# A change to a kernel

A Trainium2 kernel in raw Bass. Each change is traced through the code before it is run; then its result is given, and at the end why.

## The inputs

From the reference program:

~~~python
kernel_name = 'mk_early_fusion_d4_tok_img768_r4_2c52f2'
~~~

The reference program's inputs, by name, type and shape:

~~~text
x: float32 [16, 3, 84, 84]
txt: float32 [16, 77, 192]
L0_tok_conv_w: float32 [192, 3, 16, 16]
L0_tok_conv_b: float32 [192]
L0_tok_pos_table: float32 [1024, 192]
L0_attn_W_qkv: float32 [576, 192]
L0_attn_b_qkv: float32 [576]
L0_ffn_ln1_g: float32 [192]
L0_ffn_ln1_b: float32 [192]
L0_ffn_qkv_w: float32 [192, 576]
L0_ffn_qkv_b: float32 [576]
L0_ffn_proj_w: float32 [192, 192]
L0_ffn_proj_b: float32 [192]
L0_ffn_ln2_g: float32 [192]
L0_ffn_ln2_b: float32 [192]
L0_ffn_gate_w: float32 [192, 8]
L0_ffn_w1: float32 [8, 192, 768]
L0_ffn_b1: float32 [8, 768]
L0_ffn_w2: float32 [8, 768, 192]
L0_ffn_b2: float32 [8, 192]
L1_attn_qkv_w: float32 [576, 192]
L1_attn_qkv_b: float32 [576]
L1_attn_ln_g: float32 [192]
L1_attn_ln_b: float32 [192]
L1_ffn_ln_gamma: float32 [192]
L1_ffn_ln_beta: float32 [192]
L1_ffn_router_w: float32 [192, 8]
L1_ffn_w1: float32 [8, 192, 768]
L1_ffn_w2: float32 [8, 768, 192]
L2_attn_W_q_lin: float32 [192, 192]
L2_attn_b_q_lin: float32 [192]
L2_attn_W_k_lin: float32 [192, 192]
L2_attn_b_k_lin: float32 [192]
L2_attn_W_v_lin: float32 [192, 192]
L2_attn_b_v_lin: float32 [192]
L2_attn_W_q_loc: float32 [192, 192]
L2_attn_b_q_loc: float32 [192]
L2_attn_W_k_loc: float32 [192, 192]
L2_attn_b_k_loc: float32 [192]
L2_attn_W_v_loc: float32 [192, 192]
L2_attn_b_v_loc: float32 [192]
L2_attn_W_out: float32 [192, 192]
L2_attn_b_out: float32 [192]
L2_attn_W_g1: float32 [576, 192]
L2_attn_b_g1: float32 [192]
L2_attn_W_g2: float32 [192, 192]
L2_attn_b_g2: float32 [192]
L2_attn_gamma1: float32 [192]
L2_attn_beta1: float32 [192]
L2_ffn_P: float32 [8, 192, 16]
L2_ffn_C: float32 [8, 64, 16]
L2_ffn_W1: float32 [8, 64, 16, 32]
L2_ffn_b1: float32 [8, 64, 32]
L2_ffn_W2: float32 [8, 64, 32, 16]
L2_ffn_b2: float32 [8, 64, 16]
L2_ffn_G1: float32 [128, 64]
L2_ffn_g1b: float32 [64]
L2_ffn_G2: float32 [64, 192]
L2_ffn_g2b: float32 [192]
L3_attn_w_attn: float32 [192, 576]
L3_attn_w_proj: float32 [192, 192]
L3_attn_b_proj: float32 [192]
L3_ffn_gate_weight: float32 [16, 192]
L3_ffn_Wg: float32 [16, 768, 192]
L3_ffn_Wu: float32 [16, 768, 192]
L3_ffn_Wd: float32 [16, 192, 768]
L3_ffn_Ws_g: float32 [384, 192]
L3_ffn_Ws_u: float32 [384, 192]
L3_ffn_Ws_d: float32 [192, 384]
~~~

## The kernel

This version passes the check below. Parts that the changes do not touch are left out, as marked.

~~~python
from contextlib import ExitStack
import concourse.bass as bass
from concourse import mybir
B = 16
L = 102
NP = 25
D = 192
C = 2
K = D // C
H = 12
HD = D // H
RG = 4
HT = H // RG
HP = 32
T = B * L
CONV_K = 6
GB = 4
G = B // GB
NG = GB * L
PADS = 6
EPS = 1e-5
E01 = 8
F = 768
FM = F // 128
NS = 8
NR = 16
NM = 64
KEEP = 4
MT = NM // 4
PAIRS = ((1, 1), (1, 2), (2, 1), (2, 2), (1, 3), (3, 1), (2, 3), (3, 2))
HALF = B // 2
E3 = 16
CAP = T * 2 // E3
ROUNDS = -(-CAP // 8)
# ... lines 35 to 39 left out
TILES = (2 * T + E01 * 127) // 128
# ... lines 41 to 45 left out
AX = mybir.AxisListType
# ... lines 47 to 72 left out
    at, where = 0, {}
# ... lines 74 to 80 left out
    def at(self, name, groups=1):
        rows, start, cols = self.where[name]
        view = self.tile[0:rows, start:start + cols]
        return view if groups == 1 else view.rearrange("p (a n) -> p a n", a=groups)
class Steps:
    def __init__(self, eng, sem, before=0):
        self.eng, self.sem, self.before, self.n = eng, sem, before, 0
    def done(self, ins):
        ins.then_inc(self.sem, 1)
        self.n += 1
    def wait(self):
        self.eng.wait_ge(self.sem, self.before + self.n)
SEM_BANK = 72
def fill(pe, g, bank, n):
    halves = g["pack_const"][:, 0:256].bitcast(BF16)
    for _ in range(n):
        pe.matmul(bank, halves[:, 0:128], halves[:, :], start=True, stop=True)
# ... lines 98 to 109 left out
    def sb(self, name, shape, dt=F32):
        return self.stack.enter_context(self.nc.sbuf_tensor(f"{self.phase}_{name}", shape, dt))
# ... lines 112 to 127 left out
        ps = g["ps"]
# ... lines 129 to 167 left out
        self.stats = m.sb(name + "_stats", [L, 2, 6])
        self.moments = m.sb(name + "_moments", [L, 2, 2])
        self.shifted = m.sb(name + "_shifted", [L, 2])
        self.rstd = m.sb(name + "_rstd", [L, 2])
        self.pause = m.sb(name + "_pause", [1, 1])
        self.neg_half = g["const"].at("neg_half")
        self.var_ready, self.rstd_ready = m.sem(name + "_var_ready"), m.sem(name + "_rstd_ready")
# ... lines 175 to 190 left out
def retention(nc, g):
# ... lines 192 to 194 left out
    ps, h = g["ps"], g["h"]
    with ExitStack() as stack:
        m = Memory(nc, g, stack, "ret")
        stats = m.sb("stats", [L, GB, 6])
        moments = m.sb("moments", [L, 2, GB, 2])
        shifted = m.sb("shifted", [L, GB])
        rstd = m.sb("rstd", [L, GB])
        z = m.sb("z", [L, 2, GB, D])
        xT = m.sb("xT", [K, 2, C, GB, L])
# ... lines 204 to 208 left out
        var_ready, rstd_ready, z_ready = m.sem("var_ready"), m.sem("rstd_ready"), m.sem("z_ready")
        xT_ps, xT_ready, qk_ps, qk_ready = m.sem("xT_ps"), m.sem("xT_ready"), m.sem("qk_ps"), m.sem("qk_ready")
# ... lines 211 to 280 left out
        def _(act):
            def turned(q, a):
                act.wait_ge(xT_ps, 2 * q + a + 1)
                act.activation(xT[:, q % 2, :, 2 * a:2 * a + 2, :].rearrange("p c b n -> p c (b n)"),
                               pair_bank(0, K)[:, 0:C * 2 * L].rearrange("p (c n) -> p c n", c=C), ACT.Copy)\
                   .then_inc(xT_ready, 1)
# ... lines 287 to 303 left out
        def _(pool):
            for q in range(G):
                pool.wait_ge(var_ready, q + 1)
                pool.tensor_tensor(rstd[:, :], shifted[:, :], g["const"].at("neg_half16")[:, 0:GB], ALU.pow)\
                    .then_inc(rstd_ready, 1)
        @block.vector
        def _(dve):
            steps = Batch(dve, dve_steps)
            def normalise(q):
# ... lines 313 to 318 left out
                dve.tensor_scalar(shifted[:, :], moments[:, q % 2, :, 1], EPS, None, ALU.add).then_inc(var_ready, 1)
                dve.wait_ge(rstd_ready, q + 1)
                for b in range(GB):
                    dve.tensor_scalar(z[:, q % 2, b, :], h[:, GB * q + b, :], moments[:, q % 2, b, 0:1],
                                      rstd[:, b:b + 1], ALU.subtract, ALU.mult).then_inc(z_ready, 1)
            def add_up(q, a):
                dve.wait_ge(o_ps, 2 * q + a + 1)
                there = h[:, GB * q + 2 * a:GB * q + 2 * a + 2, :].rearrange("p b d -> p (b d)")
                dve.tensor_tensor(there, there, pair_bank(3, L)[:, 0:2 * D], ALU.add).then_inc(added, 1)
            def values_kept(q, a):
                dve.wait_ge(v_ps, 2 * q + a + 1)
                dve.tensor_tensor(v[:, 2 * a:2 * a + 2, :], pair_bank(1, L)[:, 0:2 * D].rearrange("p (b d) -> p b d", b=2),
                                  w.at("bv").unsqueeze(1).broadcast_to([L, 2, D]), ALU.add).then_inc(v_ready, 1)
            def decayed(q):
                dve.wait_ge(s_ps, q + 1)
                dve.tensor_tensor(sT[:, :, :], pair_bank(2, L)[:, 0:NG].rearrange("p (b n) -> p b n", b=GB),
                                  w.at("decay").unsqueeze(1).broadcast_to([L, GB, L]), ALU.mult).then_inc(s_ready, 1)
# ... lines 336 to 347 left out
def softmax_attention(nc, g, phase, residual, mask=None, conv=False, project=True, dram=None, experts=None,
# ... lines 349 to 352 left out
    ps, h, x = g["ps"], g["h"], g.get("x")
    two_norms = residual != "plain"
# ... lines 355 to 359 left out
    with ExitStack() as stack:
# ... lines 361 to 364 left out
        xT = m.sb("xT", [K, 2, C, L])
# ... lines 366 to 387 left out
        z_ready, xT_ps, xT_ready = m.sem("z_ready"), m.sem("xT_ps"), m.sem("xT_ready")
# ... lines 389 to 420 left out
        def _(pe):
            def transposes(n, j):
                pe.wait_ge(z_ready, 2 * n + j + 1)
# ... lines 424 to 427 left out
            def queries_and_keys(n, j):
                pe.wait_ge(xT_ready, 2 * n + j + 1)
# ... lines 430 to 445 left out
            def out_products(i, j):
                pe.wait_ge(oT_ready, 2 * i + j + 1)
                for c in range(C):
                    last = pe.matmul(y_at(j), oT[:, j, c, :], w.at("wo", C)[:, c, :],
                                     start=(c == 0), stop=(c == C - 1))
                last.then_inc(y_ps, 1)
# ... lines 452 to 516 left out
        def _(act):
            def xT_copies(n, j):
# ... lines 519 to 529 left out
                last.then_inc(xT_ready, 1)
# ... lines 531 to 600 left out
        def _(pool):
# ... lines 602 to 618 left out
            if keep:
                pool.wait_ge(raw_loaded, 16)
                for n in range(3):
# ... lines 622 to 624 left out
                    if n < 2:
                        pool.wait_ge(parts_ready, 2 * n + 1)
                        pool.tensor_tensor(raw, raw, parts[n], ALU.subtract).then_inc(parts_ready, 1)
# ... lines 628 to 639 left out
        def _(dve):
# ... lines 641 to 670 left out
            def end_last(n):
                for ins in (norm2 if two_norms else norm).apply(
                        dve, n, [(x if two_norms else h)[:, tile, :] for tile in pair(n)],
                        [z[:, j:j + 1, :] for j in range(2)]):
                    ins.then_inc(z_ready, 1)
# ... lines 676 to 720 left out
            def divide(i, j, steps):
# ... lines 722 to 727 left out
                dve.tensor_tensor(into.rearrange("p (r t n) -> p t r n", r=RG, t=HT), heads[:, :, :, 0:HD],
                                  sums.unsqueeze(3).broadcast_to([L, HT, RG, HD]), ALU.mult).then_inc(o_ready, 1)
            def add_up(i, j, steps):
                tile = ds(2 * i + j, 1)
                if project:
                    dve.wait_ge(y_ps, 2 * i + j + 1)
                    dve.tensor_tensor(y[:, j, :], y_at(j), w.at("bo"), ALU.add).then_inc(y_taken, 1)
                    dve.wait_ge(y_taken, freed + 2 * i + j + 1)
                    add = y[:, j:j + 1, :]
                else:
                    dve.wait_ge(o_ready, o_before + 2 * i + j + 1)
                    add = o[:, j:j + 1, :]
                if residual == "normed":
                    dve.tensor_tensor(x[:, tile, :], x[:, tile, :], add, ALU.add)
                else:
                    dve.tensor_tensor(h[:, tile, :], h[:, tile, :], add, ALU.add)
# ... lines 744 to 786 left out
def gated_fusion(nc, g):
    w = g["l2a"]
    ident = g["const"].at("ident")
    ps, h, x, xT, o = g["ps"], g["h"], g["x"], g["xT_all"], g["o_all"]
    with ExitStack() as stack:
# ... lines 792 to 801 left out
        gate = m.sb("gate", [L, GB, D])
# ... lines 803 to 813 left out
        fused_ready, fT_ps, fT_ready, y_ps, y_added = (
            m.sem("fused_ready"), m.sem("fT_ps"), m.sem("fT_ready"), m.sem("y_ps"), m.sem("y_added"))
# ... lines 816 to 824 left out
        def four(q):
            return slice(q * GB, (q + 1) * GB)
        @block.tensor
        def _(pe):
# ... lines 829 to 858 left out
            def mix_transposes(q):
                pe.wait_ge(lin_o_ready, q + 1)
                if q:
                    pe.wait_ge(y_added, q)
                for n in range(2):
                    for c in range(C):
                        for b in range(GB):
                            src = lin_o[:, q % 2, b, :] if n == 0 else o[:, q * GB + b, :]
                            last = pe.transpose(ps[0:K, 0, n * C + c, b * L:(b + 1) * L], src[:, c * K:(c + 1) * K],
                                                ident[0:L, 0:L])
                        last.then_inc(mixT_ps, 1)
# ... lines 870 to 877 left out
            def gate_products(q):
                pe.wait_ge(hid_ready, 2 * (q + 1))
                for b in range(GB):
                    for c in range(C):
                        last = pe.matmul(rows_at(0, 2, b), hidT[:, c, b * L:(b + 1) * L], w.at("wg2", C)[:, c, :],
                                         start=(c == 0), stop=(c == C - 1))
                last.then_inc(gate_ps, 1)
            def fused_transposes(q):
                pe.wait_ge(fused_ready, q + 1)
                for c in range(C):
                    for b in range(GB):
                        last = pe.transpose(ps[0:K, 0, c, b * L:(b + 1) * L], fused[:, b, c * K:(c + 1) * K],
                                            ident[0:L, 0:L])
                    last.then_inc(fT_ps, 1)
            def out_products(q):
                pe.wait_ge(fT_ready, 2 * (q + 1))
                for b in range(GB):
                    for c in range(C):
# ... lines 896 to 919 stand in the diff
                for n, bias in enumerate(("lin_bq", "lin_bk")):
                    for c in range(C):
                        act.wait_ge(lin_ps, 4 * q + n * C + c + 1)
# ... lines 923 to 935 left out
            def mix_copies(q):
                for n in range(2 * C):
                    act.wait_ge(mixT_ps, 4 * q + n + 1)
                    act.activation(mixT[:, n, :], ps[0:K, 0, n, 0:NG], ACT.Copy).then_inc(mixT_ready, 1)
# ... lines 940 to 944 left out
            def gate_sigmoids(q):
                act.wait_ge(gate_in, q + 1)
                act.activation(gate[:, :, :], gate[:, :, :], ACT.Sigmoid).then_inc(gate_open, 1)
            def fused_copies(q):
# ... lines 949 to 968 stand in the diff
        @block.vector
        def _(dve):
            steps = Batch(dve, dve_steps)
# ... lines 972 to 988 left out
            def lin_results(q):
                dve.wait_ge(lin_o_ps, q + 1)
                for n in range(2):
                    last = dve.tensor_scalar(lin_d[:, 2 * n:2 * n + 2].unsqueeze(2), pair_at(1, 0, n, D + 1)[:, :, D:D + 1],
# ... lines 993 to 998 left out
                    dve.wait_ge(mixT_ps, 4 * (q - 1))
                for n in range(2):
                    last = dve.tensor_tensor(lin_o[:, q % 2, 2 * n:2 * n + 2, :], pair_at(1, 0, n),
# ... lines 1002 to 1007 stand in the diff
                for n in range(2):
                    last = dve.tensor_tensor(gate[:, 2 * n:2 * n + 2, :], pair_at(0, 2, n),
                                             w.at("bg2").unsqueeze(1).broadcast_to([L, 2, D]), ALU.add)
                last.then_inc(gate_in, 1)
            def fuse(q):
                dve.wait_ge(gate_open, q + 1)
                steps.wait()
                steps.done(dve.tensor_tensor(diff[:, :, :], diff[:, :, :], gate[:, :, :], ALU.mult))
# ... lines 1016 to 1018 left out
                dve.tensor_tensor(fused[:, :, :], diff[:, :, :], o[:, four(q), :], ALU.add).then_inc(fused_ready, 1)
            def base(q):
                steps.done(dve.tensor_tensor(h[:, four(q), :], h[:, four(q), :], x[:, four(q), :], ALU.add))
                steps.wait()
                steps.done(dve.tensor_tensor(h[:, four(q), :], h[:, four(q), :],
                                             w.at("bo").unsqueeze(1).broadcast_to([L, GB, D]), ALU.add))
            def add_up(q):
                dve.wait_ge(y_ps, q + 1)
                steps.wait()
                for n in range(2):
                    pair = slice(q * GB + 2 * n, q * GB + 2 * n + 2)
# ... lines 1030 to 1051 stand in the diff
        g["o_all"] = stack.enter_context(nc.sbuf_tensor("o_all", [L, B, D], F32))
        softmax_attention(nc, g, "l2a", "keep", mask="band", project=False, dram=dram, experts="l1")
        gated_fusion(nc, g)
class Batch:
    def __init__(self, eng, sem):
        self.eng, self.sem, self.n = eng, sem, 0
    def done(self, ins):
        ins.then_inc(self.sem, 1)
        self.n += 1
    def wait(self):
        self.eng.wait_ge(self.sem, self.n)
def routed_experts(nc, g, dram, phase, pack, func, two_norms):
    w, const = g[pack], g["const"]
    ident, iota = const.at("ident"), const.at("iota")
    bias = "b2" in g["down_fields"][phase]
    ps, h, x = g["ps"], g["h"], g["x"]
    xs, ys = g["xs"], g["ys"]
    width = g["down_width"][phase]
    NE = B * E01
# ... lines 1071 to 1081 stand in the diff
        best = m.sb("best", [L, B, 8])
        place = m.sb("place", [L, B, 8], U32)
        placef = m.sb("placef", [L, B, 2])
# ... lines 1085 to 1088 left out
        picked = m.sb("picked", [L, B, 2, E01])
        both = m.sb("both", [L, B, E01])
        before = [m.sb(f"before{n}", [L, 8 + B, E01]) for n in range(2)]
        held = m.sb("held", [L, E01])
        enough = m.sb("enough", [L, E01, 13])
        tiles_of = [m.sb(f"tiles_of{n}", [L, 4 + E01]) for n in range(2)]
# ... lines 1095 to 1103 left out
        passed = m.sb("passed", [1, TILES, E01])
        ownerf = m.sb("ownerf", [1, TILES])
        owner = m.sb("owner", [1, TILES], mybir.dt.int32)
# ... lines 1107 to 1117 left out
        var_ready, rstd_ready = m.sem("var_ready"), m.sem("rstd_ready")
        z_ready, xT_ps, xT_ready = m.sem("z_ready"), m.sem("xT_ps"), m.sem("xT_ready")
        logits_ps, gap_ready, ratio_ready = m.sem("logits_ps"), m.sem("gap_ready"), m.sem("ratio_ready")
        both_ready, count_ps, slot_ready = m.sem("both_ready"), m.sem("count_ps"), m.sem("slot_ready")
        owner_ready = m.sem("owner_ready")
# ... lines 1123 to 1126 left out
        x_before = 16 * (TILES // 3) * earlier
# ... lines 1128 to 1132 left out
        block = stack.enter_context(nc.Block())
        def down_at(expert, name):
            start, cols = g["down_fields"][phase][name]
# ... lines 1136 to 1143 stand in the diff
            return ps[:, 0, 2 * (i % 2) + half, 0:3 * 128]
        def y_bank(i):
            return ps[:, 1, 2 + i % 2, 0:D]
        @block.sync
        def _(sp):
# ... lines 1149 to 1159 left out
            sp.wait_ge(z_ready, B)
            sp.dma_start(xs.rearrange("(b t) d -> t b d", b=B), z[:, 0:B, :]).then_inc(z_stored, 16)
            sp.wait_ge(owner_ready, 1)
            for i in range(3):
                load_up(i)
            for i in range(TILES):
                if i + 3 < TILES:
                    load_up(i + 3)
                if i:
                    store(i - 1)
            store(TILES - 1)
            for j in range(2):
# ... lines 1172 to 1180 stand in the diff
                if i >= 3:
                    pool.wait_ge(xtT_ps, i - 2)
                pool.indirect_dma_start(xt[:, i % 3, :], None, xs,
# ... lines 1184 to 1186 left out
        def _(pe):
# ... lines 1188 to 1207 left out
            def down_products(i, expert):
# ... lines 1209 to 1211 left out
                wd = down_at(expert, "w")
                for t in range(FM):
                    last = pe.matmul(y_bank(i), hidden[:, i % 2, t, :], wd[:, t * D:(t + 1) * D],
# ... lines 1215 to 1221 stand in the diff
                    pe.wait_ge(z_ready, q * GB + b + 1)
                    for c in range(C):
# ... lines 1224 to 1241 stand in the diff
            pe.matmul(ps[0:L, 1, 1, NE:2 * NE], const.at("earlier"), flat, start=True, stop=True)\
              .then_inc(count_ps, 1)
            pe.wait_ge(named_ready, 1)
            for n in range(2 * B):
                if n % 8 == 0:
                    pe.wait_ge(at_row_ready, n // 8 + 1)
                last = pe.matmul(ps[:, 1, 2, 0:2 * TILES], at_row[:, n, :],
# ... lines 1249 to 1252 left out
            pe.wait_ge(owner_ready, 1)
            pe.wait_ge(down_loaded, 16 * E01)
# ... lines 1255 to 1263 left out
        def _(act):
            for q in range(G):
# ... lines 1266 to 1269 left out
                last.then_inc(xT_ready, 1)
            act.wait_ge(gap_ready, 1)
            act.activation(ratio[:, :], gap[:, :], ACT.Exp).then_inc(ratio_ready, 1)
            if bias:
                act.wait_ge(owner_ready, 1)
                act.wait_ge(down_loaded, 16 * E01)
# ... lines 1276 to 1288 left out
                        last = act.activation(hidden[:, i % 2, 3 * half:3 * half + 3, :].rearrange("p t n -> p (t n)"),
                                              hid_bank(i, half), func)
                    last.then_inc(hid_ready, 1)
# ... lines 1292 to 1330 stand in the diff
            steps.done(dve.tensor_tensor(picked[:, :, :, :].rearrange("p b k e -> p (b k) e"),
                                         iota[:, 0:E01].unsqueeze(1).broadcast_to([L, 2 * B, E01]),
                                         placef[:, :, :].rearrange("p b k -> p (b k)").unsqueeze(2)
                                         .broadcast_to([L, 2 * B, E01]), ALU.is_equal))
# ... lines 1335 to 1353 left out
            steps.done(dve.tensor_tensor(enough[:, :, :], held[:, :].unsqueeze(2).broadcast_to([L, E01, 13]),
                                         iota[:, 0:13].unsqueeze(1).broadcast_to([L, E01, 13]), ALU.is_gt))
            steps.wait()
            steps.done(dve.tensor_reduce(tiles_of[0][:, 4:4 + E01], enough[:, :, :], AX.X, ALU.add))
            for n, far in enumerate((1, 2, 4)):
                steps.wait()
                steps.done(dve.tensor_tensor(tiles_of[(n + 1) % 2][:, 4:4 + E01], tiles_of[n % 2][:, 4:4 + E01],
                                             tiles_of[n % 2][:, 4 - far:4 + E01 - far], ALU.add))
            steps.wait()
            steps.done(dve.scalar_tensor_tensor(rank[:, :, :],
# ... lines 1364 to 1378 stand in the diff
            steps.wait()
            steps.done(dve.tensor_reduce(slotf[:, :, :].rearrange("p b k -> p (b k)"),
                                         where[:, :, :, :].rearrange("p b k e -> p (b k) e"), AX.X, ALU.add))
# ... lines 1382 to 1389 left out
            steps.done(dve.tensor_tensor(at_tile[:, :, :], iota[:, 0:TILES].unsqueeze(1).broadcast_to([L, 2 * B, TILES]),
                                         splitf[:, 0, :].unsqueeze(2).broadcast_to([L, 2 * B, TILES]), ALU.is_equal))
            steps.wait()
            dve.tensor_tensor(named[:, :, 0, :], at_tile[:, :, :],
                              const.at("sample").unsqueeze(2).broadcast_to([L, 2 * B, TILES]), ALU.mult)
            dve.tensor_scalar(named[:, :, 1, :], at_tile[:, :, :], const.at("token"), None, ALU.mult)\
               .then_inc(named_ready, 1)
            for n in range(0, 2 * B, 8):
# ... lines 1398 to 1403 stand in the diff
            dve.scalar_tensor_tensor(tokens[:, :], token_sums[:, 0:TILES], float(L), token_sums[:, TILES:2 * TILES],
                                     ALU.mult, ALU.add).then_inc(tokens_ready, 1)
            def rows_turned(i):
# ... lines 1407 to 1409 left out
                for c in range(C):
                    last = dve.tensor_scalar(xtT[:, i % 2, c, :], turned(i)[:, c * 128:(c + 1) * 128],
                                             w.at("g")[:, c:c + 1], w.at("b")[:, c:c + 1], ALU.mult, ALU.add)
# ... lines 1413 to 1425 left out
            if bias:
                dve.wait_ge(owner_ready, 1)
                dve.wait_ge(down_loaded, 16 * E01)
# ... lines 1429 to 1434 left out
def sub_gates(nc, g, dram, sub, base):
    w = g["l2f"]
    ident = g["const"].at("ident")
    ps, h = g["ps"], g["h"]
# ... lines 1439 to 1441 left out
    with ExitStack() as stack:
        m = Memory(nc, g, stack, f"l2g{base}")
        stats = m.sb("stats", [L, HALF, 6])
        moments = m.sb("moments", [L, HALF, 2])
        shifted = m.sb("shifted", [L, HALF])
        rstd = m.sb("rstd", [L, HALF])
        z = m.sb("z", [L, GB, D])
        xT = m.sb("xT", [K, 2, C * L])
# ... lines 1450 to 1453 left out
        best = m.sb("best", [L, NS, 8])
        kept = m.sb("kept", [L, HALF, NS, 8])
# ... lines 1456 to 1461 left out
        gate = m.sb("gate", [L, 2, NS, NM])
# ... lines 1463 to 1466 left out
        var_ready, rstd_ready, z_ready = m.sem("var_ready"), m.sem("rstd_ready"), m.sem("z_ready")
        xT_ps, xT_ready, sT_ps, sT_ready = m.sem("xT_ps"), m.sem("xT_ready"), m.sem("sT_ps"), m.sem("sT_ready")
# ... lines 1469 to 1522 left out
        def _(pool):
            pool.wait_ge(var_ready, 1)
            pool.tensor_tensor(rstd[:, :], shifted[:, :], g["const"].at("neg_half16")[:, 0:HALF], ALU.pow)\
                .then_inc(rstd_ready, 1)
        @block.tensor
        def _(pe):
            def turn_rows(n):
                pe.wait_ge(z_ready, n + 1)
                if n >= 2:
                    pe.wait_ge(z1_left, n - 1)
                for c in range(C):
                    last = pe.transpose(zT_at(n)[:, c * L:(c + 1) * L], z[:, n % GB, c * K:(c + 1) * K], ident[0:L, 0:L])
                last.then_inc(xT_ps, 1)
            def project(n):
                pe.wait_ge(xT_ready, n + 1)
# ... lines 1538 to 1591 left out
        def _(act):
            def turned(n):
# ... lines 1594 to 1596 left out
                act.activation(xT[:, n % 2, :], zT_at(n), ACT.Copy).then_inc(xT_ready, 1)
# ... lines 1598 to 1673 left out
        def _(dve):
# ... lines 1675 to 1684 left out
            dve.tensor_scalar(shifted[:, :], moments[:, :, 1], EPS, None, ALU.add).then_inc(var_ready, 1)
            def normed(n):
                if n >= GB:
                    dve.wait_ge(xT_ps, n - GB + 1)
                dve.tensor_scalar(z[:, n % GB, :], h[:, base + n, :], moments[:, n, 0:1], rstd[:, n:n + 1],
                                  ALU.subtract, ALU.mult).then_inc(z_ready, 1)
            def z_first_left(n):
# ... lines 1692 to 1694 left out
                dve.tensor_tensor(z_left[:, n % 2, :], sT_at(n), z_parts[:, 0, n, :], ALU.subtract).then_inc(z1_left, 1)
# ... lines 1696 to 1699 left out
            def g_first_left(n):
# ... lines 1701 to 1703 left out
                dve.tensor_tensor(g_left[:, :, :], gT_at(n).rearrange("p (a n) -> p a n", a=4),
                                  g_parts[:, n // GB, 0, :, n % GB, :], ALU.subtract).then_inc(g1_left, 1)
            def g_third(n):
                dve.wait_ge(g2_ready, n + 1)
                dve.tensor_tensor(g_parts[:, n // GB, 2, :, n % GB, :], g_left[:, :, :],
                                  g_parts[:, n // GB, 1, :, n % GB, :], ALU.subtract).then_inc(g3_ready, 1)
            def fews(c):
                mine = kept[:, c * GB:(c + 1) * GB, :, :].rearrange("p b s k -> p (b s) k")
                dve.tensor_tensor(few[:, :, :], mine[:, :, 0:KEEP], mine[:, :, 0:1].broadcast_to([L, GB * NS, KEEP]),
                                  ALU.subtract).then_inc(few_ready, 1)
# ... lines 1714 to 1727 left out
            dve.wait_ge(rstd_ready, 1)
# ... lines 1729 to 1731 left out
            for n in range(HALF):
# ... lines 1733 to 1742 left out
                dve.tensor_scalar(minus[:, n % 2, :], best[:, :, 0], -1.0, None, ALU.mult).then_inc(minus_ready, 1)
# ... lines 1744 to 1761 left out
                dve.scalar_tensor_tensor(gate[:, n % 2, :, :], marked[:, :, 0:NM], MARK, expo[:, :, :],
                                         ALU.is_ge, ALU.mult).then_inc(gate_ready, 1)
# ... lines 1764 to 1770 left out
def sub_experts(nc, g, sub, base):
    w = g["l2f"]
    ps, comb = g["ps"], sub["comb"]
# ... lines 1774 to 1778 left out
    ups, gates, kept = 4, 3, 6
    order = [(2 * r + half, t, r) for half in range(2) for t in range(MT) for r in range(RG)]
    with ExitStack() as stack:
# ... lines 1782 to 1796 left out
        def _(pe):
# ... lines 1798 to 1802 left out
            def gates_spread(n, q):
                s, t, r = order[n]
                pe.wait_ge(gated_ready, tiles * q + ago(gates, n) + 1 + kept)
                pe.matmul(gate_bank(n), spread[:, t % 8, :], gs[:, 2 * (s % 2) + t // 8, r, ds(q * GB, GB), :],
                          start=True, stop=True).then_inc(gate_ps, 1)
            def second(n, q):
                if n % per_half == 0:
                    pe.wait_ge(comb_ready, 2 * q + n // per_half + 1)
                pe.wait_ge(gated_ready, kept + tiles * q + n + RG)
# ... lines 1812 to 1817 left out
            with pe.Fori(0, chunks) as q:
                up_products(0, q)
                for n in range(tiles):
                    if n + 1 < tiles:
                        up_products(n + 1, q)
                    gates_spread(n, q)
# ... lines 1824 to 1829 stand in the diff
            with act.Fori(0, chunks) as q:
                for n, (s, t, r) in enumerate(order):
                    act.wait_ge(up_ps, tiles * q + n + 1)
                    act.wait_ge(gated_ready, tiles * q + ago(kept, n) + 1 + kept)
                    act.activation(hidden[:, n % kept, :], up_bank(n), ACT.Gelu_apprx_tanh,
                                   bias=w.at("b1")[:, s * MT + t:s * MT + t + 1]).then_inc(hid_ready, 1)
        @block.vector
        def _(dve):
            dve.sem_inc(gated_ready, kept)
            dve.sem_inc(comb_ready, 1)
            with dve.Fori(0, chunks) as q:
                def add_sums(half):
# ... lines 1842 to 1846 left out
                    dve.tensor_tensor(part, part, per_sum[:, half, ds(q * GB, GB), :], ALU.mult).then_inc(comb_ready, 1)
# ... lines 1848 to 1855 left out
def sub_output(nc, g, sub):
    w = g["l2f"]
    ps, h, comb = g["ps"], g["h"], sub["comb"]
    with ExitStack() as stack:
        m = Memory(nc, g, stack, "l2o")
        hT = m.sb("hT", [64, 2, L])
        y = m.sb("y", [L, 2, D])
        h_ps, h_ready, y_ps, y_ready, added = m.sem("h_ps"), m.sem("h_ready"), m.sem("y_ps"), m.sem("y_ready"), m.sem("added")
# ... lines 1864 to 1869 stand in the diff
                    for half in range(2):
                        last = pe.matmul(ps[0:64, j, 1, 0:L], w.at("g1", 2)[:, half, :], comb[:, half, ds(2 * i + j, 1), :],
                                         start=(half == 0), stop=(half == 1))
# ... lines 1873 to 1899 left out
        def sb(name, shape, dt=F32):
            return stack.enter_context(nc.sbuf_tensor("sub_" + name, shape, dt))[:]
# ... lines 1902 to 1911 left out
def chosen_feed_forward(nc, g, dram, out):
    w = g["l3f"]
    ident = g["const"].at("ident")
    ps, h = g["ps"], g["h"]
# ... lines 1916 to 1918 left out
    with ExitStack() as stack:
        m = Memory(nc, g, stack, "l3c")
        x = m.sb("x", [L, B, D])
        xT = m.sb("xT", [K, C, B, L])
        stats = m.sb("stats", [L, B, 6])
        moments = m.sb("moments", [L, B, 2])
        shifted = m.sb("shifted", [L, B])
        rstd = m.sb("rstd", [L, B])
        score = m.sb("score", [2 * E3, T // 2])
        value = m.sb("value", [2 * E3, ROUNDS * 8])
        place = m.sb("place", [2 * E3, ROUNDS * 8], U32)
# ... lines 1930 to 1950 left out
        norm_steps, var_ready, rstd_ready, z_ready = m.sem("norm_steps"), m.sem("var_ready"), m.sem("rstd_ready"), m.sem("z_ready")
        xT_ps, xT_ready = m.sem("xT_ps"), m.sem("xT_ready")
# ... lines 1953 to 1973 left out
        def _(sp):
# ... lines 1975 to 1988 left out
            sp.wait_ge(z_ready, B)
# ... lines 1990 to 1998 left out
        def _(pe):
            for q in range(G):
                if q >= 2:
                    pe.wait_ge(xT_ready, 2 * (q - 1))
                for b in range(GB):
                    pe.wait_ge(z_ready, q * GB + b + 1)
# ... lines 2005 to 2008 left out
            for q in range(G // 2):
                pe.wait_ge(xT_ready, 2 * (q + 3))
# ... lines 2011 to 2088 left out
        def _(act):
            for q in range(G):
                act.wait_ge(xT_ps, q + 1)
                for c in range(C):
                    act.activation(xT[:, c, q * GB:(q + 1) * GB, :], z_bank(q, c).rearrange("p (b n) -> p b n", b=GB),
                                   ACT.Copy).then_inc(xT_ready, 1)
# ... lines 2095 to 2126 left out
        def _(pool):
            pool.wait_ge(var_ready, 1)
            pool.tensor_tensor(rstd[:, :], shifted[:, :], g["const"].at("neg_half16"), ALU.pow).then_inc(rstd_ready, 1)
            for q in range(G):
                for t in range(SM):
# ... lines 2132 to 2134 left out
                    pool.tensor_tensor(hidden[:, q % 2, t, :], act_gate[:, q % 2, t, :], act_up[:, q % 2, t, :],
                                       ALU.mult).then_inc(hidden_ready, 1)
# ... lines 2137 to 2162 left out
        def _(dve):
            norms = Batch(dve, norm_steps)
            for b in range(B):
                norms.done(dve.bn_stats(stats[:, b, :], h[:, b, :]))
            norms.wait()
            for b in range(B):
                norms.done(dve.bn_aggr(moments[:, b, :], stats[:, b, :]))
            norms.wait()
            dve.tensor_scalar(shifted[:, :], moments[:, :, 1], EPS, None, ALU.add).then_inc(var_ready, 1)
            dve.wait_ge(rstd_ready, 1)
            for b in range(B):
                dve.tensor_scalar(x[:, b, :], h[:, b, :], moments[:, b, 0:1], rstd[:, b:b + 1],
                                  ALU.subtract, ALU.mult).then_inc(z_ready, 1)
# ... lines 2176 to 2217 left out
            for e in range(E3):
                for t in range(FM):
# ... lines 2220 to 2223 left out
                    dve.tensor_tensor(expert_hidden[:, e % 2, t, :, :].rearrange("p a n -> p (a n)"),
                                      expert_gate[:, n % 4, :], up_bank(n)[:, 2 * L:4 * L], ALU.mult).then_inc(up_used, 1)
# ... lines 2226 to 2231 left out
             "ps": stack.enter_context(nc.psum_tensor("ps", [128, 2, 4, 512], F32)),
# ... lines 2233 to 2307 left out
    steps = np.arange(L)
# ... lines 2309 to 2404 left out
~~~

## The check

Each version is built for the chip and then run in the instruction-level simulator with its race detector on. The run must end, and the outputs must be finite and agree with the reference within bounds. A version can fail by a data race, a semaphore race, a deadlock, NaN or inf, wrong values, a read of memory that it has not written, or a refusal by the build. The simulator fills memory that was never written with NaN and refuses most reads of bytes that still belong to an earlier tile.

## Change 1, to the kernel above

~~~diff
--- before.py
+++ after.py
@@ -896,24 +896,23 @@
                         last = pe.matmul(rows_at(0, 2, b), fT[:, c, b * L:(b + 1) * L], w.at("wo", C)[:, c, :],
                                          start=(c == 0), stop=(c == C - 1))
                 last.then_inc(y_ps, 1)
-            for q in range(G + 1):
+            for q in range(G + 2):
                 if q < G:
                     lin_products(q)
-                if q:
-                    mix_transposes(q - 1)
+                if q >= 2:
+                    fused_transposes(q - 2)
+                    out_products(q - 2)
                 if q < G:
                     lin_values(q)
-                if q:
+                if 1 <= q <= G:
+                    mix_transposes(q - 1)
                     gate_hidden(q - 1)
                 if q < G:
                     lin_scores(q)
-                if q:
+                if 1 <= q <= G:
                     gate_products(q - 1)
                 if q < G:
                     lin_outputs(q)
-                if q:
-                    fused_transposes(q - 1)
-                    out_products(q - 1)
         @block.scalar
         def _(act):
             def lin_copies(q):
@@ -949,20 +948,20 @@
                 for c in range(C):
                     act.wait_ge(fT_ps, 2 * q + c + 1)
                     act.activation(fT[:, c, :], ps[0:K, 0, c, 0:NG], ACT.Copy).then_inc(fT_ready, 1)
-            for q in range(G + 1):
+            for q in range(G + 2):
                 if q < G:
                     lin_copies(q)
-                if q:
-                    mix_copies(q - 1)
+                if q >= 2:
+                    fused_copies(q - 2)
                 if q < G:
                     lin_exponentials(q)
-                if q:
+                if 1 <= q <= G:
+                    mix_copies(q - 1)
                     hidden(q - 1)
                 if q < G:
                     score_copies(q)
-                if q:
+                if 1 <= q <= G:
                     gate_sigmoids(q - 1)
-                    fused_copies(q - 1)
         @block.gpsimd
         def _(pool):
             pool.memset(lin_v[:, :, D:D + 1], 1.0).then_inc(ones_ready, 1)
@@ -1002,6 +1001,8 @@
                                              lin_d[:, 2 * n:2 * n + 2].unsqueeze(2).broadcast_to([L, 2, D]), ALU.mult)
                 last.then_inc(lin_o_ready, 1)
             def differences(q):
+                if q:
+                    dve.wait_ge(fused_ready, q)
                 steps.done(dve.tensor_tensor(diff[:, :, :], lin_o[:, q % 2, :, :], o[:, four(q), :], ALU.subtract))
             def gates(q):
                 dve.wait_ge(gate_ps, q + 1)
@@ -1030,22 +1031,24 @@
                     last = dve.tensor_tensor(h[:, pair, :], h[:, pair, :], pair_at(0, 2, n), ALU.add)
                 last.then_inc(y_added, 1)
             dve.wait_ge(ones_ready, 1)
-            for q in range(G + 1):
+            for q in range(G + 2):
                 if q < G:
                     lows(q)
-                if q:
+                if 1 <= q <= G:
                     differences(q - 1)
+                if q >= 2:
+                    add_up(q - 2)
+                if 1 <= q <= G:
                     base(q - 1)
                 if q < G:
                     values(q)
                     features(q)
-                if q:
+                if 1 <= q <= G:
                     gates(q - 1)
                 if q < G:
                     lin_results(q)
-                if q:
+                if 1 <= q <= G:
                     fuse(q - 1)
-                    add_up(q - 1)
 def local_and_linear(nc, g, dram):
     with ExitStack() as stack:
         g["xT_all"] = stack.enter_context(nc.sbuf_tensor("xT_all", [K, C, B + 2, L], F32))
@@ -1071,11 +1074,15 @@
     with ExitStack() as stack:
         m = Memory(nc, g, stack, phase)
         neg_half = const.at("neg_half16")
-        stats = m.sb("stats", [L, B, 6])
-        moments = m.sb("moments", [L, B, 2])
-        shifted = m.sb("shifted", [L, B])
-        rstd = m.sb("rstd", [L, B])
+        norms = 1 + two_norms
+        stats = m.sb("stats", [L, norms, B, 6])
+        moments = m.sb("moments", [L, norms, B, 2])
+        shifted = m.sb("shifted", [L, norms, B])
+        rstd = m.sb("rstd", [L, norms, B])
         z0 = x
+        order = [(0, q) for q in range(G)]
+        if two_norms:
+            order = [(0, 0), (0, 1), (1, 0), (0, 2), (1, 1), (0, 3), (1, 2), (1, 3)]
         z = g["rows_z"]
         xT = m.sb("xT", [K, C, B * L])
         logits = m.sb("logits", [L, B, E01])
@@ -1136,8 +1143,12 @@
             return down[:, ds(expert, 1), start:start + cols].squeeze(1)
         def expert_of(eng, i):
             return eng.value_load(owner[0:1, i:i + 1], min_val=0, max_val=E01 - 1)
+        def four(q):
+            return slice(q * GB, (q + 1) * GB)
         def z_bank(q, c):
             return ps[0:K, 0, 2 * (q % 2) + c, 0:NG]
+        def logits_at(q):
+            return ps[0:L, 1, q, 0:GB * E01]
         def turned(i):
             return ps[0:K, 1, i % 2, 0:C * 128]
         def hid_bank(i, half):
@@ -1172,9 +1183,10 @@
                 sp.wait_ge(stored[j], 16 * ((TILES + 1 - j) // 2))
         @block.gpsimd
         def _(pool):
-            for n in range(1 + two_norms):
-                pool.wait_ge(var_ready, n + 1)
-                pool.tensor_tensor(rstd[:, :], shifted[:, :], neg_half, ALU.pow).then_inc(rstd_ready, 1)
+            for at, (n, q) in enumerate(order):
+                pool.wait_ge(var_ready, at + 1)
+                pool.tensor_tensor(rstd[:, n, four(q)], shifted[:, n, four(q)], neg_half[:, 0:GB], ALU.pow)\
+                    .then_inc(rstd_ready, 1)
             pool.wait_ge(z_stored, 16)
             pool.wait_ge(tokens_ready, 1)
             for i in range(TILES):
@@ -1215,7 +1227,7 @@
                                      start=(t == 0), stop=(t == FM - 1))
                 last.then_inc(y_ps, 1)
             fill(pe, g, ps[:, 0, 0, :], 28)
-            for q in range(G):
+            def turn_rows(q):
                 if q >= 2:
                     pe.wait_ge(xT_ready, q - 1)
                 for b in range(GB):
@@ -1224,18 +1236,19 @@
                         last = pe.transpose(z_bank(q, c)[:, b * L:(b + 1) * L], z[:, q * GB + b, c * K:(c + 1) * K],
                                             ident[0:L, 0:L])
                 last.then_inc(xT_ps, 1)
-                if q:
-                    pe.wait_ge(xT_ready, q)
-                    for b in range((q - 1) * GB, q * GB):
-                        for c in range(C):
-                            pe.matmul(ps[0:L, 1, 0, b * E01:(b + 1) * E01], xT[:, c, b * L:(b + 1) * L],
-                                      w.at("gate", C)[:, c, :], start=(c == 0), stop=(c == C - 1))
-            pe.wait_ge(xT_ready, G)
-            for b in range((G - 1) * GB, B):
-                for c in range(C):
-                    last = pe.matmul(ps[0:L, 1, 0, b * E01:(b + 1) * E01], xT[:, c, b * L:(b + 1) * L],
-                                     w.at("gate", C)[:, c, :], start=(c == 0), stop=(c == C - 1))
-            last.then_inc(logits_ps, 1)
+            def gate_products(q):
+                pe.wait_ge(xT_ready, q + 1)
+                for b in range(GB):
+                    for c in range(C):
+                        last = pe.matmul(logits_at(q)[:, b * E01:(b + 1) * E01],
+                                         xT[:, c, (q * GB + b) * L:(q * GB + b + 1) * L],
+                                         w.at("gate", C)[:, c, :], start=(c == 0), stop=(c == C - 1))
+                last.then_inc(logits_ps, 1)
+            turn_rows(0)
+            for q in range(G):
+                if q + 1 < G:
+                    turn_rows(q + 1)
+                gate_products(q)
             pe.wait_ge(both_ready, 1)
             flat = both[:, :, :].rearrange("p b e -> p (b e)")
             pe.matmul(ps[0:L, 1, 1, 0:NE], const.at("ones"), flat, start=True, stop=True)
@@ -1292,39 +1305,73 @@
         @block.vector
         def _(dve):
             steps = Batch(dve, dve_steps)
-            def normalise_all(n, src, dst, each):
-                for b in range(B):
-                    steps.done(dve.bn_stats(stats[:, b, :], src[:, b, :]))
+            residual = z0 if two_norms else x
+            source, result_of = ([h, z0], [z0, z]) if two_norms else ([x], [z])
+            def spread_of(n, q):
+                for b in range(q * GB, (q + 1) * GB):
+                    steps.done(dve.bn_stats(stats[:, n, b, :], source[n][:, b, :]))
                 steps.wait()
-                for b in range(B):
-                    steps.done(dve.bn_aggr(moments[:, b, :], stats[:, b, :]))
+                for b in range(q * GB, (q + 1) * GB):
+                    steps.done(dve.bn_aggr(moments[:, n, b, :], stats[:, n, b, :]))
                 steps.wait()
-                dve.tensor_scalar(shifted[:, :], moments[:, :, 1], EPS, None, ALU.add).then_inc(var_ready, 1)
-                dve.wait_ge(rstd_ready, n + 1)
-                for b in range(B):
-                    each(dve.tensor_scalar(dst[:, b, :], src[:, b, :], moments[:, b, 0:1], rstd[:, b:b + 1],
-                                           ALU.subtract, ALU.mult))
+                dve.tensor_scalar(shifted[:, n, four(q)], moments[:, n, four(q), 1], EPS, None, ALU.add)\
+                   .then_inc(var_ready, 1)
+            def scaled(n, q):
+                dve.wait_ge(rstd_ready, order.index((n, q)) + 1)
+                for b in range(q * GB, (q + 1) * GB):
+                    ins = dve.tensor_scalar(result_of[n][:, b, :], source[n][:, b, :], moments[:, n, b, 0:1],
+                                            rstd[:, n, b:b + 1], ALU.subtract, ALU.mult)
+                    if n == norms - 1:
+                        ins.then_inc(z_ready, 1)
+                    else:
+                        steps.done(ins)
+                if n < norms - 1:
+                    steps.wait()
+            def kept(q):
+                steps.done(dve.tensor_tensor(h[:, four(q), :], h[:, four(q), :], residual[:, four(q), :], ALU.add))
+            def two_best(q):
+                dve.wait_ge(logits_ps, q + 1)
+                steps.done(dve.tensor_copy(logits[:, four(q), :].rearrange("p b e -> p (b e)"), logits_at(q)))
+                steps.wait()
+                for b in range(q * GB, (q + 1) * GB):
+                    last = dve.max(best[:, b, :], logits[:, b, :])
+                steps.done(last)
+                steps.wait()
+                for b in range(q * GB, (q + 1) * GB):
+                    last = dve.max_index(place[:, b, :], best[:, b, :], logits[:, b, :])
+                steps.done(last)
             for n in range(2):
                 dve.memset(before[n][:, 0:8, :], 0.0)
                 steps.done(dve.memset(tiles_of[n][:, 0:4], 0.0))
-            residual = x
             if two_norms:
-                normalise_all(0, h, z0, steps.done)
-                steps.wait()
-                residual = z0
-            normalise_all(int(two_norms), residual, z, lambda ins: ins.then_inc(z_ready, 1))
-            steps.done(dve.tensor_tensor(h[:, 0:B, :], h[:, 0:B, :], residual[:, 0:B, :], ALU.add))
-            dve.wait_ge(logits_ps, 1)
-            steps.done(dve.tensor_copy(logits[:, :, :].rearrange("p b e -> p (b e)"), ps[0:L, 1, 0, 0:NE]))
-            steps.wait()
-            for b in range(B):
-                last = dve.max(best[:, b, :], logits[:, b, :])
-            steps.done(last)
-            steps.wait()
+                spread_of(0, 0)
+                spread_of(0, 1)
+                scaled(0, 0)
+                spread_of(1, 0)
+                for q in range(1, G):
+                    if q + 1 < G:
+                        spread_of(0, q + 1)
+                    scaled(0, q)
+                    spread_of(1, q)
+                    scaled(1, q - 1)
+                    if q >= 2:
+                        kept(q - 2)
+                scaled(1, G - 1)
+                kept(G - 2)
+            else:
+                spread_of(0, 0)
+                for q in range(G):
+                    if q + 1 < G:
+                        spread_of(0, q + 1)
+                    scaled(0, q)
+                    if q:
+                        kept(q - 1)
+            two_best(0)
+            two_best(1)
+            two_best(2)
+            kept(G - 1)
+            two_best(3)
             dve.tensor_tensor(gap[:, :], best[:, :, 1], best[:, :, 0], ALU.subtract).then_inc(gap_ready, 1)
-            for b in range(B):
-                last = dve.max_index(place[:, b, :], best[:, b, :], logits[:, b, :])
-            steps.done(last)
             steps.wait()
             steps.done(dve.tensor_copy(placef[:, :, :], place[:, :, 0:2]))
             steps.wait()
@@ -1364,15 +1411,6 @@
                                                 tiles_of[1][:, 3:3 + E01].unsqueeze(1).broadcast_to([L, B, E01]), 128.0,
                                                 rank[:, :, :], ALU.mult, ALU.add))
             steps.wait()
-            steps.done(dve.tensor_tensor(passed[:, :, :], iota[0:1, 0:TILES].unsqueeze(2).broadcast_to([1, TILES, E01]),
-                                         tiles_of[1][0:1, 4:4 + E01].unsqueeze(1).broadcast_to([1, TILES, E01]),
-                                         ALU.is_ge))
-            steps.wait()
-            steps.done(dve.tensor_reduce(ownerf[:, :], passed[:, :, :], AX.X, ALU.add))
-            steps.wait()
-            steps.done(dve.tensor_scalar(ownerf[:, :], ownerf[:, :], float(E01 - 1), None, ALU.min))
-            steps.wait()
-            dve.tensor_copy(owner[:, :], ownerf[:, :]).then_inc(owner_ready, 1)
             for k in range(2):
                 last = dve.tensor_tensor(where[:, :, k, :], picked[:, :, k, :], rank[:, :, :], ALU.mult)
             steps.done(last)
@@ -1398,6 +1436,15 @@
                 dve.tensor_tensor(at_row[:, n:n + 8, :], iota.unsqueeze(1).broadcast_to([L, 8, 128]),
                                   splitf[:, 1, n:n + 8].unsqueeze(2).broadcast_to([L, 8, 128]), ALU.is_equal)\
                    .then_inc(at_row_ready, 1)
+            steps.done(dve.tensor_tensor(passed[:, :, :], iota[0:1, 0:TILES].unsqueeze(2).broadcast_to([1, TILES, E01]),
+                                         tiles_of[1][0:1, 4:4 + E01].unsqueeze(1).broadcast_to([1, TILES, E01]),
+                                         ALU.is_ge))
+            steps.wait()
+            steps.done(dve.tensor_reduce(ownerf[:, :], passed[:, :, :], AX.X, ALU.add))
+            steps.wait()
+            steps.done(dve.tensor_scalar(ownerf[:, :], ownerf[:, :], float(E01 - 1), None, ALU.min))
+            steps.wait()
+            dve.tensor_copy(owner[:, :], ownerf[:, :]).then_inc(owner_ready, 1)
             dve.wait_ge(tokens_ps, 1)
             dve.tensor_copy(token_sums[:, :], ps[:, 1, 2, 0:2 * TILES]).then_inc(sums_kept, 1)
             dve.wait_ge(sums_kept, 1)
@@ -1824,6 +1871,8 @@
                     if n % RG == RG - 1 and n > RG:
                         second(n - 2 * RG + 1, q)
                 second(tiles - RG, q)
+            if base:
+                fill(pe, g, ps[:, 0, 0, :], 6)
         @block.scalar
         def _(act):
             act.sem_inc(hid_ready, ups)
@@ -1864,6 +1913,7 @@
         block = stack.enter_context(nc.Block())
         @block.tensor
         def _(pe):
+            fill(pe, g, ps[:, 1, 0, :], 8)
             with pe.Fori(0, B // 2) as i:
                 for j in range(2):
                     pe.wait_ge(h_ready, 2 * i + j + 1)
~~~

### Trace

1. Hunks in order.
 - gated_fusion PE, ACT, DVE: `range(G + 2)`. fused_transposes, out_products, fused_copies and add_up run for q-2, and mix follows lin_values or lin_exponentials. PSUM (0,0..3); sems fused_ready, fT_ps, fT_ready, y_ps, y_added. `differences` gains a fused_ready wait.
 - routed_experts: stats, moments, shifted and rstd gain a `norms` axis. New `order`, `four`, `logits_at` (banks (1,q)). Pool works in eight or four pieces, PE is split into turn_rows and gate_products, and DVE gets spread_of, scaled, kept and two_best. The owner block moves after at_row.
 - sub_experts: six fills of (0,0) after the loop if base. sub_output: eight fills of (1,0) before the loop.

2. gated_fusion trips, G=4. PE trip 0: lin parts of 0. Trip 1: lin_products(1), lin_values(1), mix(0), gate_hidden(0), lin_scores(1), gate_products(0), lin_outputs(1). Trip 2 adds fused_transposes(0), out_products(0) before lin_values(2). Trip 4: fused(2), mix(3), gates(3). Trip 5: fused(3) only. Every index 0..3 occurs once on PE, ACT and DVE, with add_up(3) in DVE trip 5.

3. Does `diff` get overwritten while fuse still reads it? In DVE trip 2, `differences(1)` waits `fused_ready >= 1`, which the last add of fuse(0), issued in trip 1, increments. In trip 4 it waits 3, fuse(2). Closed, and the waited instructions are earlier on the same queue, so no cycle.

4. Does `fused` (one buffer) get overwritten before PE reads it? fuse(1) is in DVE trip 2, after add_up(0), which waits `y_ps >= 1`. out_products(0) follows fused_transposes(0) on PE, and the Trainium skill's TensorE page states that matmuls complete in program order. So the reads are over. For fuse(3), add_up(2) waits 3. Closed.

5. Banks (0,0..3). fused_transposes(0) in trip 2 writes (0,0),(0,1). It needs `fused_ready >= 1`, behind gate_open 1, behind ACT's mix_copies(0) and hidden(0), so those readers have ended. out_products(0) writes (0,2),(0,3), last read by gates(0), which precedes fuse(0) on DVE. mix_transposes(1) then has `pe.wait_ge(y_added, 1)`, so add_up(0) has read (0,2),(0,3); and out_products(0) waited `fT_ready >= 2`, so ACT has read (0,0),(0,1). In trip 4, mix(3) waits y_added 3, add_up(2). Closed.

6. Did lin_values(1) rely on mix(0)'s `lin_o_ready` wait, since lin_results(0) reads `pair_at(1, 0, n)`? For q of 2 or more, the fused_ready wait follows lin_results(q-1) on DVE (fuse(q-2) comes after it). For q=1 only lin_products' own waits remain, and those lines are left out. lin_products fills four groups of 408 columns, four banks. It ran straight behind out_products in the old order, while add_up still read (0,2),(0,3), and the y_added wait sat in mix; so its banks likely lie in half 1, and then it must itself have waited for lin_results. No fault shown.

7. Is there a cycle in trip 2? lin_products(2), ACT lin_copies(2), DVE lows(2) go first. fused_transposes(0) needs fuse(0) of trip 1. ACT fused_copies(0) follows and frees out_products(0), then add_up(0). ACT lin_exponentials(2) comes next, then DVE values and features. mix(1) needs y_added 1, already issued ahead. gates(1) follows gate_products(1), and gate_sigmoids(1) follows score_copies(2), fed by lin_scores(2). Nothing waits on a later trip in the printed lines. `fT` is safe: fused_copies(1) waits transposes(1), behind out_products(0) on PE.

8. add_up and base: add_up(0) in trip 2 does `steps.wait()`, which covers base(0) of trip 1. base(1) touches other rows of h. Closed.

9. routed norms order. Two norms on DVE: spread (0,0),(0,1),(1,0), then q=1: (0,2),(1,1); q=2: (0,3),(1,2); q=3: (1,3). The `order` list is the same eight. One norm: (0,0)..(0,3), the same. Pool waits at+1; scaled waits order.index+1, for (1,3) value 8, always after its var_ready was issued. Each piece has its own columns of shifted and rstd, so Pool writing one while DVE reads another does not overlap. `neg_half[:, 0:GB]` is the width 4 that retention also uses.

10. Is z0 read before it is written? scaled(0,q) ends in `steps.wait()` before spread_of(1,q), scaled(1,q) and kept(q). h rows are read by scaled(0,q) before kept(q) changes them. kept runs for 0,1,2 then 3 in both forms. z_ready is incremented 16 times in row order, as turn_rows waits.

11. turn_rows and gate_products: sequence t0,t1,g0,t2,g1,t3,g2,g3. t2 waits xT_ready 1, so z_bank(0) was copied; t3 waits 2; g3 waits 4. The logits land in banks (1,0..3), 32 columns each; DVE reads bank (1,q) after `logits_ps >= q+1`, when PE only writes other banks. Groups in one bank are sequential, so a start flag clears no open group. Counts in (1,1) wait both_ready, issued after two_best(3), so the reads of (1,1) and (1,2) are finished.

12. two_best: logits copied, waited, max, waited, max_index. gap reads best after the wait in two_best(3); place is read after the `steps.wait()` kept behind gap. best and place are written for all 16 samples.

13. The owner block: tiles_of[1] is last written with far=4 and not rewritten in the printed lines; the wait before `where` remains. Internal waits travel with it. PE's token products need only named_ready and at_row_ready, issued earlier, and DVE raises owner_ready before waiting tokens_ps, so there is no cycle. Sync and ACT merely start later.

14. Fills. In sub_experts the last `second` has n = tiles-RG, so it waits kept + tiles*(q+1): all gated tiles done, hence gelu and gate reads over. Could (0,0) be the sums bank still read by DVE? Its address is left out; four up banks plus three gate banks plus one fit eight, and nothing printed puts sums at (0,0). The sub_output fill precedes its matmuls on the same queue, in a new Block. Its operands are those of the fill already in use.

15. Space: stats and its kin grow by about 640 bytes per partition in the two-norm case; no total can be formed.

16. Forecast: the riskiest access is mix_transposes overwriting (0,2),(0,3) after the delayed add_up, closed by `pe.wait_ge(y_added, q)`. Residual doubt lies in the unseen bank maps of lin_values and the sums. No printed line fails, so a pass is expected.

Verdict before the run: it passes the check (chance of passing: 86 in 100).

### Result

The version passed the check. It also gave the right result on a Trainium2 chip.

## Why change 1 passed

A near version failed with a data race:

~~~text
RaceCondition: Single-core race (core 0)
WRITE(l2b_diff) without proper synchronization with prior op READ(l2b_diff) which is DVE instruction #1828, but this WRITE is only synchronized with DVE instructions through #1827.
Prior Instruction I-13521 : DVE TensorTensor wait:S[l2b_dve_steps]>=8 out=[dt.float32@l2b_fused_set:[[768, 102], [1, 768]]] in=[dt.float32@l2b_diff_set:[[768, 102], [1, 768]], dt.float32@o_all_set:[[3072, 102], [1, 768]]] op=AluOpType.add  update:S[l2b_fused_ready]++1
[cut]
~~~

From that version to this one:

~~~diff
--- before.py
+++ after.py
@@ -1002,4 +1002,6 @@
                 last.then_inc(lin_o_ready, 1)
             def differences(q):
+                if q:
+                    dve.wait_ge(fused_ready, q)
                 steps.done(dve.tensor_tensor(diff[:, :, :], lin_o[:, q % 2, :, :], o[:, four(q), :], ALU.subtract))
             def gates(q):
~~~

The easiest break is the single `diff` buffer. `fuse(q)` ends with an add that reads `diff` and increments `fused_ready`, not the `steps` count, so `steps.wait()` does not cover it.

Before the change, `add_up(q - 1)` followed `fuse(q - 1)` in the same trip. Its wait on `y_ps` implied that add had finished, since `fused_transposes` waits `fused_ready` before `out_products` raises `y_ps`. Now `add_up(q - 2)` comes one trip later, after `differences(q - 1)`. In trip 2 `differences(1)` would therefore overwrite `diff` with nothing ordering it after `fuse(0)`.

The near version lacks the two added lines, and its message fits: the prior read is the add into `l2b_fused` that updates `l2b_fused_ready`, instruction #1828, and the write of `l2b_diff` is ordered only through #1827. The printed part of the message does not name the writing instruction; the two added lines stand directly before the write in `differences`, the first write of `diff` after that read, and with them the version passes, so it is that write. Here `dve.wait_ge(fused_ready, q)` orders it: 1, 2, 3 for `differences(1)`, `(2)`, `(3)`.

The rule comes from the message: for two DVE instructions, an earlier place on the queue does not order a write after a read there. The Trainium skill's VectorE page measures read-after-write hazards on one engine; it gives no measurement of this write-after-read. The near version on a chip: not run.

The trace in hindsight. The forecast was right. Step 3 decided it: it asked whether `differences` overwrites `diff` while `fuse` reads it, and closed it with `fused_ready >= 1` for `differences(1)`. It did not spell out that the old protection was `add_up` waiting `y_ps` in the same trip.

Recounted: eight norm pieces, `kept` for 0 to 3, 32 logit columns a bank, 640 bytes of growth.

Step 6 inferred the banks of `lin_products`, which stand in left-out lines, and step 14 the place of the sums bank. The pass shows that no fault arose there in the simulator, though it prints no bank addresses; the chip run gave the right result.

To carry over. When software pipelining moves a consumer to a later trip, check which single-buffered tile its wait also protected; here `add_up`'s wait on `y_ps` had covered the last read of `diff`, and the new order needs something else that orders it, here a wait on the semaphore that this read increments.
